# A change to a kernel

A Trainium2 kernel in raw Bass. Each change is traced through the code before it is run; then its result is given, and at the end why.

## The inputs

From the reference program:

~~~python
kernel_name = 'mk_sandwich_d1_jaxref_r8_02bf34'
~~~

The reference program's inputs, by name, type and shape:

~~~text
L0_attn_x: float32 [16, 256, 128]
L0_attn_W_in: float32 [128, 512]
L0_attn_b_in: float32 [512]
L0_attn_conv_w: float32 [256, 1, 4]
L0_attn_conv_b: float32 [256]
L0_attn_W_xp: float32 [256, 32]
L0_attn_b_xp: float32 [32]
L0_attn_W_dt: float32 [256, 256]
L0_attn_b_dt: float32 [256]
L0_attn_A_log: float32 [256, 16]
L0_attn_D_skip: float32 [256]
L0_attn_W_out: float32 [256, 128]
L0_attn_b_out: float32 [128]
L0_attn_alpha: float32 [128]
L0_attn_beta: float32 [128]
L0_ffn_weight: float32 [128, 128]
L0_ffn_bias: float32 [128]
~~~

## The kernel

This version passes the check below. Parts that the changes do not touch are left out, as marked.

~~~python
from contextlib import ExitStack
import concourse.bass as bass
from concourse import mybir
F32 = mybir.dt.float32
BF16 = mybir.dt.bfloat16
I32 = mybir.dt.int32
ALU = mybir.AluOpType
ACT = mybir.ActivationFunctionType
AX_X = mybir.AxisListType.X
ABSMAX = bass.bass_isa.ReduceOp.absmax
P = 128
DM = 128
DI = 256
HALVES = DI // P
DS = 16
TAPS = 4
L = 256
BATCH = 16
PAIR = 2
PAIRS = BATCH // PAIR
TC = L // P
CH = PAIR * TC
TOK = PAIR * L
SG = 2
UNITS = (DS // SG) * PAIR
BANK = 512
EXP_LN_TABLE = 6
SILU_TABLE = 18
WARM_UP = 24
LAG_T, LAG_C, LAG_A = 2, 3, 3
LEAD = 1
DECAYS, DIAGS, STATES, TERMS = 2, 4, 4, 4
SUMS = UNITS - PAIR
LN_EPS = 1e-5
STD_EPS = 1e-6
FP8_MAX = 448.0
EXP_BITS = 0x7F800000
FP8_LEAST = 2.0 ** -6
SOFTPLUS_LINEAR = 40.0
ROUND_AT = 1.5 * 2.0 ** 20
POOL_STEPS = dict(front_root=(3,), front_residual=(12,), sum_states=(4,), back_root=(10, 12, 14))
ACT_STEPS = dict(front_xin=(1, 2), front_silu=(6,), front_xnT=(8,), front_exp=(11,), front_log=(11,), front_uT=(15, 15))
PE_STEPS = dict(front_in=(0, 1, 5, 6), front_transpose=(7,), front_dt=(8, 9), front_bc=(10,), front_ut=(14, 14),
                back_y=(4, 5), back_out=(7,), back_transpose=(15,))
DVE_STEPS = dict(front_stats=(0,), front_conv=(1, 1, 2, 2), front_norm=(3,), front_dt=(8, 9), front_bc=(11,),
                 front_delta=(12,), front_u=(12,), back_y=(4, 5), back_gate=(5,), back_norms=(7, 7, 10, 10, 12, 12, 14), back_amax=(15,),
                 back_h2T=(15,))
def due(steps, name, n):
    return [k for k, unit in enumerate(steps[name]) if unit == n]
class Pair:
    def __init__(self, value, least=None):
        self.v = value
        self.least = value if least is None else least
    def plus(self, k):
        return Pair(self.v + k, self.least + k)
    def after(self, d):
        if isinstance(self.v, int):
            return self.v >= d
        assert self.least >= d
        return True
def nth(pair, per, k):
    return pair.v * per + k
def trailing(pair, par, n, lag):
    if n >= lag:
        return pair, par, n - lag
    if not pair.after(1):
        return None
    return pair.plus(-1), 1 - par, n - lag + UNITS
def build_sandwich(nc, x, W_in, b_in, conv_w, conv_b, W_xp, b_xp, W_dt, b_dt, A_log, D_skip,
                   W_out, b_out, alpha, beta, ffn_w, ffn_b, out):
    ctx = ExitStack()
    with ctx:
        def sb(name, shape, dt=F32):
            return ctx.enter_context(nc.sbuf_tensor(name, shape, dt))
        def ps(name, shape):
            return ctx.enter_context(nc.psum_tensor(name, shape, F32))
        def sem(name):
            return ctx.enter_context(nc.semaphore(name))
# ... lines 79 to 98 left out
        fb_r = sb("fb_r", [P, DM])
        ident = sb("ident", [P, P])
        minus_half = sb("minus_half", [P, CH])
        half = sb("half", [P, CH])
# ... lines 103 to 121 left out
        diag = sb("diag", [P, DIAGS, TC, SG, P])
        state = sb("state", [P, STATES, HALVES, SG, L])
        term = sb("term", [P, TERMS, TC, SG, DI])
        acc = sb("acc", [P, 2, PAIR, TC, SG, DI])
        ysumT = sb("ysumT", [P, CH, DI])
        yv = sb("yv", [P, HALVES, TOK])
        yg = sb("yg", [P, HALVES, TOK])
        res = sb("res", [P, CH * DM])
        nrm = sb("nrm", [P, CH * DM])
        bst = sb("bst", [P, CH, 6])
        bmv = sb("bmv", [P, CH, 2])
        bvar = sb("bvar", [P, CH])
        bstd = sb("bstd", [P, CH])
        bstd2 = sb("bstd2", [P, CH])
        bscale = sb("bscale", [P, CH])
        h2 = sb("h2", [P, CH * DM])
        amax_p = sb("amax_p", [P, PAIRS])
        amax_1 = sb("amax_1", [P, 1])
        wq_amax = sb("wq_amax", [P, 1])
        wq_all = sb("wq_all", [P, 1])
        wq_scale = sb("wq_scale", [P, 4])
        wq_m = sb("wq_m", [P, 3, DM])
        wqT = sb("wqT", [P, DM], BF16)
        x_amax = sb("x_amax", [P, 1])
        x_scale = sb("x_scale", [P, 4])
        xq = sb("xq", [P, 2, TOK], BF16)
        fst = sb("fst", [P, CH, 6])
        fmv = sb("fmv", [P, CH, 2])
        fvar = sb("fvar", [P, CH])
        frstd = sb("frstd", [P, 2, CH])
        fshift = sb("fshift", [P, 2, CH])
        state_flat = state[:, :, :, :, :].rearrange("p r h s t -> p (r h s t)")
        term_flat = term[:, :, :, :, :].rearrange("p r c s t -> p (r c s t)")
        tq, mq, rq, fo = (state_flat[:, 2 * TOK * k:2 * TOK * (k + 1)].rearrange("p (r n) -> p r n", r=2)
                          for k in range(4))
        ff, fn = (term_flat[:, 2 * TOK * k:2 * TOK * (k + 1)].rearrange("p (r n) -> p r n", r=2)
                  for k in range(2))
        drive = ps("drive", [P, 2, HALVES, SG * L])
        hT = ps("hT", [P, TC, SG * DI])
        fbank = ps("fbank", [P, BANK])
        bbank = ps("bbank", [P, BANK])
        dve_waited = sem("dve_waited")
        pool_waited = sem("pool_waited")
        x_first = sem("x_first")
        x_rest = sem("x_rest")
        w_in_loaded = sem("w_in_loaded")
        conv_loaded = sem("conv_loaded")
        wm_loaded = sem("wm_loaded")
        wr_loaded = sem("wr_loaded")
        zeroed = sem("zeroed")
        ident_zero = sem("ident_zero")
        ident_ready = sem("ident_ready")
        consts_ready = sem("consts_ready")
        a_exp_ready = sem("a_exp_ready")
        a_neg_ready = sem("a_neg_ready")
        ln1_stats = sem("ln1_stats")
        ln1_mv = sem("ln1_mv")
        ln1_var = sem("ln1_var")
        ln1_rstd = sem("ln1_rstd")
        xn_ready = sem("xn_ready")
        xnb_ready = sem("xnb_ready")
        xnT_ready = sem("xnT_ready")
        xnT_full = sem("xnT_full")
        front_full = sem("front_full")
        xin_ready = sem("xin_ready")
        conv_tap = sem("conv_tap")
        xc_ready = sem("xc_ready")
        sz_ready = sem("sz_ready")
        dt_ready = sem("dt_ready")
        dt_low = sem("dt_low")
        sp_exp = sem("sp_exp")
        sp_log = sem("sp_log")
        delta_ready = sem("delta_ready")
        u_ready = sem("u_ready")
        bc_ready = sem("bc_ready")
        uT_ready = sem("uT_ready")
        decay_ready = sem("decay_ready")
        diag_ready = sem("diag_ready")
        drive_ready = sem("drive_ready")
        scan_done = sem("scan_done")
        hT_ready = sem("hT_ready")
        term_ready = sem("term_ready")
        sum_done = sem("sum_done")
        ysum_ready = sem("ysum_ready")
        back_full = sem("back_full")
        y_ready = sem("y_ready")
        gated = sem("gated")
        res_ready = sem("res_ready")
        b_step = sem("b_step")
# ... lines 211 to 224 left out
        m_step = sem("m_step")
        r_ready = sem("r_ready")
        xq_ready = sem("xq_ready")
        f_full = sem("f_full")
        f_ready = sem("f_ready")
        f_stats = sem("f_stats")
        f_mv = sem("f_mv")
        f_var = sem("f_var")
        f_rstd = sem("f_rstd")
        f_shift = sem("f_shift")
        f_norm = sem("f_norm")
        f_out = sem("f_out")
        stored = [sem("stored_even"), sem("stored_odd")]
        x_v = x.rearrange("b l d -> (b l) d").rearrange("(k p) d -> p k d", p=P)
        out_v = out.rearrange("b l d -> (b l) d").rearrange("(k p) d -> p k d", p=P)
        x_k = x_all[:, :].rearrange("p (k d) -> p k d", d=DM)
        B_STEPS = 13
        block = ctx.enter_context(nc.Block())
        first_banks = [drive[:, 0, 0, :], drive[:, 0, 1, :], drive[:, 1, 0, :], drive[:, 1, 1, :],
                       fbank[:, :], bbank[:, :], hT[:, 0, :], drive[:, 0, 0, :], drive[:, 0, 1, :]]
        def is_first(pr):
            return isinstance(pr.v, int) and pr.v == 0
        def front_bank(pr, k):
            if is_first(pr):
                return first_banks[k]
            return bbank[:, :] if k == 8 else fbank[:, :]
        def x_bank(early):
            return hT[:, 1, :] if early else fbank[:, :]
        def chunks(t):
            return t.rearrange("p (j d) -> p j d", d=DM)
        def on_chunks(row):
            return row.unsqueeze(1).to_broadcast([P, CH, row.shape[-1]])
        def column(vector):
            return vector.rearrange("(h p) -> p h", p=P)
        def row(vector):
            return vector.rearrange("(a n) -> a n", a=1).to_broadcast([P, vector.shape[0]])
        @block.sync
        def _(sp):
            slow = dict(allow_slow_non_contiguous=True)
            sp.dma_start(x_k[:, 0:CH, :], x_v[:, 0:CH, :]).then_inc(x_first, 16)
            sp.dma_start(w_in[:, :], W_in).then_inc(w_in_loaded, 16)
            sp.dma_start(bin_c[:, :], column(b_in), **slow).then_inc(w_in_loaded, 16)
            sp.dma_start(cw[:, :, :], conv_w.rearrange("(h p) a k -> p h (a k)", p=P)).then_inc(conv_loaded, 16)
            sp.dma_start(cb[:, :], column(conv_b), **slow).then_inc(conv_loaded, 16)
            sp.dma_start(w_dt[:, :, :], W_dt.rearrange("(h p) n -> p h n", p=P)).then_inc(wm_loaded, 16)
            sp.dma_start(bdt[:, :], column(b_dt), **slow).then_inc(wm_loaded, 16)
            sp.dma_start(w_xp[:, :, :], W_xp.rearrange("(h p) n -> p h n", p=P)).then_inc(wm_loaded, 16)
            sp.dma_start(bxp_r[:, :], row(b_xp)).then_inc(wm_loaded, 16)
            sp.dma_start(a_log[:, :, :], A_log.rearrange("(h p) n -> p h n", p=P)).then_inc(wm_loaded, 16)
            sp.dma_start(x_k[:, CH:PAIRS * CH, :], x_v[:, CH:, :]).then_inc(x_rest, 16)
            sp.dma_start(dskip[:, :], column(D_skip), **slow).then_inc(wr_loaded, 16)
            sp.dma_start(w_out[:, :, :], W_out.rearrange("(h p) n -> p h n", p=P)).then_inc(wr_loaded, 16)
            sp.dma_start(bout_r[:, :], row(b_out)).then_inc(wr_loaded, 16)
            sp.dma_start(alpha_r[:, :], row(alpha)).then_inc(wr_loaded, 16)
            sp.dma_start(beta_r[:, :], row(beta)).then_inc(wr_loaded, 16)
            sp.dma_start(fb_r[:, :], row(ffn_b)).then_inc(wr_loaded, 16)
            sp.dma_start(w_ffn[:, :], ffn_w).then_inc(wr_loaded, 16)
            with sp.Fori(0, PAIRS // 2) as i:
                for par in range(2):
                    grp = Pair(i * 2 + par, par)
                    sp.wait_ge(f_out, nth(grp, 1, 1))
                    sp.dma_start(out_v[:, bass.ds(grp.v * CH, CH), :], chunks(fo[:, par, :])).then_inc(stored[par], 16)
            for par in range(2):
                sp.wait_ge(stored[par], 16 * PAIRS // 2)
        @block.gpsimd
        def _(pool):
            pool.memset(ident[:, :], 0.0).then_inc(ident_zero, 1)
            pool.memset(minus_half[:, :], -0.5).then_inc(consts_ready, 1)
            pool.memset(half[:, :], 0.5).then_inc(consts_ready, 1)
            pool.memset(x_all[:, PAIRS * TOK:], 0.0).then_inc(consts_ready, 1)
            pool.wait_ge(ident_zero, 1)
            pool.affine_select(out=ident[:, :], in_=ident[:, :], compare_op=ALU.not_equal, fill=1.0, base=0,
                               pattern=[[-1, P]], channel_multiplier=1).then_inc(ident_ready, 1)
            pool.wait_ge(consts_ready, 3)
            def front_root(pr):
                pool.wait_ge(ln1_var, nth(pr, 1, 1))
                nc.gpsimd.tensor_tensor(rstd1[:, :], var1[:, :], minus_half[:, :], ALU.pow).then_inc(ln1_rstd, 1)
            def front_residual(pr, par):
                pool.wait_ge(xn_ready, nth(pr, 1, 1))
                if pr.after(2):
                    pool.wait_ge(res_ready, nth(pr.plus(-1), 1, 0))
                if not pr.after(1):
                    pool.wait_ge(wr_loaded, 16 * 7)
                nc.gpsimd.tensor_tensor(chunks(xnb[:, par, :]), chunks(xn[:, par, :]), on_chunks(bout_r[:, :]), ALU.add)\
                    .then_inc(xnb_ready, 1)
            def diag_b(pr, par, n):
                g, b = n // PAIR, n % PAIR
                if n == 0:
                    pool.wait_ge(bc_ready, nth(pr, 3, 2))
                old = trailing(pr, par, n, DIAGS)
                if old:
                    pool.wait_ge(drive_ready, nth(old[0], 2 * UNITS, 2 * old[2] + 2))
                pool.sem_inc(pool_waited, 1)
                b_cols = Bt[:, par, g, b, :, :].rearrange("p c s -> p (c s)").unsqueeze(2).to_broadcast([P, TC * SG, P])
# ... lines 319 to 330 left out
            def sum_states(pr, par):
                pool.wait_ge(sum_done, nth(pr, SUMS, SUMS))
                for b in range(PAIR):
                    nc.gpsimd.tensor_tensor(ysumT[:, TC * b:TC * b + TC, :], acc[:, par, b, :, 0, :],
                                            acc[:, par, b, :, 1, :], ALU.add).then_inc(ysum_ready, 1)
            def back_root(pr, k):
                pool.wait_ge(b_var, nth(pr, 3, k + 1))
                nc.gpsimd.tensor_tensor(bstd[:, :], bvar[:, :], (half if k == 0 else minus_half)[:, :], ALU.pow)\
                    .then_inc(b_root, 1)
            def slot(pr, par, front, back, units=UNITS):
                for n in range(units):
                    if units == UNITS and n + LEAD < units:
                        diag_b(pr, par, n + LEAD)
                    elif front:
                        diag_b(pr.plus(1), 1 - par, n + LEAD - units)
                    old = trailing(pr, par, n, LAG_A)
                    if old:
                        add_terms(*old)
                    nxt, npar, prv, ppar = pr.plus(1), 1 - par, pr.plus(-1), 1 - par
                    if front:
                        for _ in due(POOL_STEPS, "front_root", n):
                            front_root(pr.plus(2))
                        for _ in due(POOL_STEPS, "front_residual", n):
                            front_residual(nxt, npar)
                    if back:
                        for _ in due(POOL_STEPS, "sum_states", n):
                            sum_states(prv, ppar)
                        for k in due(POOL_STEPS, "back_root", n):
                            back_root(prv, k)
# ... lines 360 to 365 left out
            nc.gpsimd.partition_all_reduce(wq_all[:, :], wq_amax[:, :], P, ABSMAX).then_inc(wq_global, 1)
            slot(Pair(0), 0, True, False)
            with pool.Fori(0, (PAIRS - 2) // 2) as i:
                for k in range(2):
                    slot(Pair(i * 2 + (1 + k), 1 + k), 1 - k, True, True)
            slot(Pair(PAIRS - 1), 1, False, True)
            slot(Pair(PAIRS), 0, False, False, LAG_A)
            sum_states(Pair(PAIRS - 1), 1)
# ... lines 374 to 377 left out
            def round_up(grp, par):
                pool.wait_ge(t_ready, nth(grp, 1, 1))
                pool.wait_ge(m_step, nth(grp, 2, 2))
                nc.gpsimd.tensor_tensor(rq[:, par, :], tq[:, par, :], mq[:, par, :], ALU.add).then_inc(r_ready, 1)
            def last_root(grp, par):
                pool.wait_ge(f_var, nth(grp, 1, 1))
                nc.gpsimd.tensor_tensor(frstd[:, par, :], fvar[:, :], minus_half[:, :], ALU.pow).then_inc(f_rstd, 1)
            def last_sum(grp, par):
                pool.wait_ge(f_norm, nth(grp, 1, 1))
                if grp.after(2):
                    pool.wait_ge(stored[par], (grp.v - par) * 8)
                nc.gpsimd.tensor_tensor(fo[:, par, :], fn[:, par, :], x_all[:, bass.ds(grp.v * TOK, TOK)], ALU.add)\
                    .then_inc(f_out, 1)
            def tail(grp, par, new=True, old=True):
                if new:
                    round_up(grp, par)
                if old:
                    last_root(grp.plus(-1), 1 - par)
                    last_sum(grp.plus(-1), 1 - par)
# ... lines 397 to 405 left out
        def _(act):
            def front_xnT(pr, early=False):
                act.wait_ge(xnT_full, nth(pr, 1, 1))
                nc.scalar.activation(xnT[:, :], x_bank(early), ACT.Copy).then_inc(xnT_ready, 1)
            def front_xin(pr, h):
                act.wait_ge(front_full, nth(pr, 9, 1 + h))
# ... lines 412 to 415 left out
            def front_silu_x(pr, par):
                act.wait_ge(conv_tap, nth(pr, 2 * TAPS, 2 * TAPS))
                if pr.after(2):
                    act.wait_ge(y_ready, nth(pr.plus(-2), 2, 2))
                nc.scalar.activation(xc[:, par, :, :], cv[:, :, :, :].rearrange("p h b t -> p h (b t)"), ACT.Silu)\
                    .then_inc(xc_ready, 1)
            def front_silu_z(pr, par, h):
                act.wait_ge(front_full, nth(pr, 9, 3 + h))
                if pr.after(2):
                    act.wait_ge(gated, nth(pr.plus(-2), 1, 1))
                nc.scalar.activation(sz[:, par, h, :], front_bank(pr, 2 + h), ACT.Silu,
                                     bias=bin_c[:, HALVES + h:HALVES + h + 1]).then_inc(sz_ready, 1)
            def load_table(table):
                act.add_instruction(mybir.InstLoadActFuncSet(
                    act_func_set_id=table, name=nc.get_next_instruction_name(), engine=act.engine,
                    ins=[], outs=[]))
            def front_exp(pr):
                act.wait_ge(dt_low, nth(pr, 1, 1))
                nc.scalar.activation(dt_e[:, :, :], dt_e[:, :, :], ACT.Exp).then_inc(sp_exp, 1)
            def front_log(pr):
                act.wait_ge(sp_exp, nth(pr, 1, 1))
                nc.scalar.activation(dt_e[:, :, :], dt_e[:, :, :], ACT.Ln, bias=1.0).then_inc(sp_log, 1)
            def front_uT(pr, par, k):
                act.wait_ge(front_full, nth(pr, 9, 8 + k))
                nc.scalar.activation(uT[:, par, 2 * k:2 * k + 2, :],
                                     front_bank(pr, 7 + k).rearrange("p (j d) -> p j d", d=DI), ACT.Copy)\
                    .then_inc(uT_ready, 1)
            def exp_decay(pr, par, g):
                if g == 0:
                    act.wait_ge(delta_ready, nth(pr, 1, 1))
                old = trailing(pr, par, PAIR * g + 1, PAIR * DECAYS)
                if old:
                    act.wait_ge(scan_done, nth(old[0], 2 * UNITS, 2 * old[2] + 2))
                for h in range(HALVES):
                    for s in range(SG):
                        last = nc.scalar.activation(decay[:, g % DECAYS, h, :, s, 1:], delta[:, par, h, :, 1:],
                                                    ACT.Exp, scale=a_neg[:, h, SG * g + s:SG * g + s + 1])
                last.then_inc(decay_ready, 1)
            def scale_c(pr, par, n):
# ... lines 455 to 458 left out
                        act.wait_ge(sum_done, nth(old[0], SUMS, old[2] - PAIR + 1))
                if n == 0:
                    act.wait_ge(bc_ready, nth(pr, 3, 3))
                for c in range(TC):
                    act.wait_ge(hT_ready, nth(pr, 2 * UNITS, 2 * n + c + 1))
                    for s in range(SG):
                        dst = acc[:, par, b, c, s, :] if g == 0 else term[:, n % TERMS, c, s, :]
                        last = nc.scalar.activation(dst, hT[:, c, DI * s:DI * s + DI], ACT.Copy,
                                                    scale=Ct[:, par, TC * b + c, SG * g + s:SG * g + s + 1])
                    last.then_inc(term_ready, 1)
            def slot(pr, par, front, back, units=UNITS):
                for n in range(units):
                    if units == UNITS and n % PAIR == 0 and not (is_first(pr) and n == 0):
                        exp_decay(pr, par, n // PAIR)
                    old = trailing(pr, par, n, LAG_C)
                    if old:
                        scale_c(*old)
                    nxt, npar = pr.plus(1), 1 - par
                    if front:
                        for k in due(ACT_STEPS, "front_xin", n):
                            front_xin(nxt, k)
                        for _ in due(ACT_STEPS, "front_silu", n):
                            front_silu_z(nxt, npar, 0)
                            front_silu_x(nxt, npar)
                            front_silu_z(nxt, npar, 1)
                            load_table(EXP_LN_TABLE)
                        for _ in due(ACT_STEPS, "front_xnT", n):
                            front_xnT(pr.plus(2))
                        for _ in due(ACT_STEPS, "front_exp", n):
                            front_exp(nxt)
                        for _ in due(ACT_STEPS, "front_log", n):
                            front_log(nxt)
                        for k in due(ACT_STEPS, "front_uT", n):
                            front_uT(nxt, npar, k)
            load_table(SILU_TABLE)
            act.wait_ge(zeroed, 2)
            front_xnT(Pair(0), early=True)
            act.wait_ge(w_in_loaded, 16 * 2)
            for h in range(HALVES):
                front_xin(Pair(0), h)
            for h in range(HALVES):
                front_silu_z(Pair(0), 0, h)
            front_silu_x(Pair(0), 0)
            load_table(EXP_LN_TABLE)
            front_xnT(Pair(1), early=True)
            act.wait_ge(wm_loaded, 16 * 5)
            nc.scalar.activation(a_exp[:, :, :], a_log[:, :, :], ACT.Exp).then_inc(a_exp_ready, 1)
            front_exp(Pair(0))
            front_log(Pair(0))
            act.wait_ge(a_neg_ready, 1)
            exp_decay(Pair(0), 0, 0)
            for k in range(2):
                front_uT(Pair(0), 0, k)
            slot(Pair(0), 0, True, False)
            with act.Fori(0, (PAIRS - 2) // 2) as i:
                for k in range(2):
                    slot(Pair(i * 2 + (1 + k), 1 + k), 1 - k, True, True)
            slot(Pair(PAIRS - 1), 1, False, True)
            slot(Pair(PAIRS), 0, False, False, LAG_C)
            def scale_x(grp, par):
                if grp.after(2):
                    act.wait_ge(r_ready, grp.v - 1)
                nc.scalar.activation(tq[:, par, :], h2T[:, bass.ds(grp.v * TOK, TOK)], ACT.Copy,
                                     scale=x_scale[:, 1:2]).then_inc(t_ready, 1)
            def last_norm(grp, par):
                act.wait_ge(f_shift, nth(grp, 1, 1))
                if grp.after(2):
                    act.wait_ge(f_out, grp.v - 1)
                for j in range(CH):
                    last = nc.scalar.activation(fn[:, par, DM * j:DM * j + DM], ff[:, par, DM * j:DM * j + DM],
                                                ACT.Identity, bias=fshift[:, par, j:j + 1],
                                                scale=frstd[:, par, j:j + 1])
                last.then_inc(f_norm, 1)
            def tail(grp, par, new=True, old=True):
                if new:
                    scale_x(grp, par)
                if old:
                    last_norm(grp.plus(-2), par)
            act.wait_ge(xs_step, 3)
            tail(Pair(0), 0, old=False)
            tail(Pair(1), 1, old=False)
            tail(Pair(2), 0)
            tail(Pair(3), 1)
            with act.Fori(2, PAIRS // 2) as i:
                for k in range(2):
                    tail(Pair(i * 2 + k, 4 + k), k)
            tail(Pair(PAIRS), 0, new=False)
            tail(Pair(PAIRS + 1), 1, new=False)
        @block.tensor
        def _(pe):
            front_read = [(xin_ready, 2, 1), (xin_ready, 2, 2), (sz_ready, 2, 1), (sz_ready, 2, 2),
                          (dt_ready, 2, 1), (dt_ready, 2, 2), (bc_ready, 3, 3), (uT_ready, 2, 1), (uT_ready, 2, 2)]
            back_read = [(y_ready, 2, 1), (y_ready, 2, 2), (res_ready, 1, 1), (h2T_ready, 1, 1)]
            def bank_free(reads, pr, k):
                if k and not (reads is front_read and is_first(pr)):
                    signal, per, count = reads[k - 1]
                    pe.wait_ge(signal, nth(pr, per, count))
            def front_transpose(pr, par, free=None, early=False):
                pe.wait_ge(xn_ready, nth(pr, 1, 1))
                if free:
                    pe.wait_ge(*free)
                for j in range(CH):
                    last = nc.tensor.transpose(x_bank(early)[:, P * j:P * j + P], xn[:, par, DM * j:DM * j + DM], ident[:, :])
                last.then_inc(xnT_full, 1)
            def front_in(pr, k):
                if k == 0:
                    pe.wait_ge(xnT_ready, nth(pr, 1, 1))
                    if pr.after(1):
                        pe.wait_ge(uT_ready, nth(pr, 2, 0))
                bank_free(front_read, pr, k)
                nc.tensor.matmul(front_bank(pr, k), w_in[:, P * k:P * k + P], xnT[:, :], start=True, stop=True)\
                    .then_inc(front_full, 1)
            def front_dt(pr, par, m):
                if m == 0:
                    pe.wait_ge(xc_ready, nth(pr, 1, 1))
                if m == 0 and pr.after(1):
                    pe.wait_ge(xnT_ready, nth(pr, 1, 2))
                bank_free(front_read, pr, 4 + m)
                for h in range(HALVES):
                    last = nc.tensor.matmul(front_bank(pr, 4 + m), w_dt[:, h, P * m:P * m + P], xc[:, par, h, :],
                                            start=(h == 0), stop=(h == HALVES - 1))
                last.then_inc(front_full, 1)
            def front_bc(pr, par):
                bank_free(front_read, pr, 6)
                for j in range(CH):
                    for h in range(HALVES):
                        last = nc.tensor.matmul(front_bank(pr, 6)[:, 2 * DS * j:2 * DS * (j + 1)], xc[:, par, h, P * j:P * j + P],
                                                w_xp[:, h, :], start=(h == 0), stop=(h == HALVES - 1))
                last.then_inc(front_full, 1)
            def front_ut(pr, k):
                if k == 0:
                    pe.wait_ge(u_ready, nth(pr, 1, 1))
                if k == 0:
                    bank_free(front_read, pr, 7)
                elif pr.after(2):
                    pe.wait_ge(res_ready, nth(pr.plus(-2), 1, 1))
                dst = front_bank(pr, 7 + k)
                for jj in range(2):
                    j = 2 * k + jj
                    for h in range(HALVES):
                        last = nc.tensor.transpose(dst[:, DI * jj + P * h:DI * jj + P * h + P],
                                                   u[:, h, P * j:P * j + P], ident[:, :])
                last.then_inc(front_full, 1)
            def drive_unit(pr, par, n):
# ... lines 603 to 607 left out
                for h in range(HALVES):
                    if old:
                        pe.wait_ge(scan_done, nth(old[0], 2 * UNITS, 2 * old[2] + h + 1))
                    dst = drive[:, n % 2, h, :].rearrange("p (s t) -> p s t", s=SG)
                    for c in range(TC):
                        last = nc.tensor.matmul(dst[:, :, P * c:P * c + P], uT[:, par, TC * b + c, P * h:P * h + P],
                                                diag[:, n % DIAGS, c, :, :], start=True, stop=True)
                    last.then_inc(drive_ready, 1)
            def transpose_states(pr, par, n):
                pe.wait_ge(scan_done, nth(pr, 2 * UNITS, 2 * n + 2))
                old = trailing(pr, par, n, 1)
                for c in range(TC):
                    if old:
                        pe.wait_ge(term_ready, nth(old[0], 2 * UNITS, 2 * old[2] + c + 1))
                    for s in range(SG):
                        for h in range(HALVES):
                            last = nc.tensor.transpose(hT[:, c, DI * s + P * h:DI * s + P * h + P],
                                                       state[:, n % STATES, h, s, P * c:P * c + P], ident[:, :])
                    last.then_inc(hT_ready, 1)
            def back_y(pr, h):
# ... lines 628 to 630 left out
                for j in range(CH):
                    last = nc.tensor.transpose(bbank[:, P * j:P * j + P], ysumT[:, j, P * h:P * h + P], ident[:, :])
                last.then_inc(back_full, 1)
            def back_out(pr):
                pe.wait_ge(gated, nth(pr, 1, 1))
                bank_free(back_read, pr, 2)
                for j in range(CH):
                    for h in range(HALVES):
                        last = nc.tensor.matmul(bbank[:, DM * j:DM * j + DM], yg[:, h, P * j:P * j + P],
                                                w_out[:, h, :], start=(h == 0), stop=(h == HALVES - 1))
                last.then_inc(back_full, 1)
            def back_transpose(pr, uT_next=True):
                pe.wait_ge(h2_ready, nth(pr, 1, 1))
                bank_free(back_read, pr, 3)
                if uT_next:
                    pe.wait_ge(uT_ready, nth(pr.plus(2), 2, 2))
                for j in range(CH):
                    last = nc.tensor.transpose(bbank[:, P * j:P * j + P], h2[:, DM * j:DM * j + DM], ident[:, :])
                last.then_inc(back_full, 1)
            def slot(pr, par, front, back, units=UNITS):
                for n in range(units):
                    if units == UNITS:
                        drive_unit(pr, par, n)
                    old = trailing(pr, par, n, LAG_T)
                    if old:
                        transpose_states(*old)
                    nxt, npar, prv = pr.plus(1), 1 - par, pr.plus(-1)
                    if front:
                        for k in due(PE_STEPS, "front_in", n):
                            front_in(nxt, k)
                        for _ in due(PE_STEPS, "front_transpose", n):
                            front_transpose(pr.plus(2), par, (sz_ready, nth(nxt, 2, 2)))
                        for m in due(PE_STEPS, "front_dt", n):
                            front_dt(nxt, npar, m)
                        for _ in due(PE_STEPS, "front_bc", n):
                            front_bc(nxt, npar)
                        for k in due(PE_STEPS, "front_ut", n):
                            front_ut(nxt, k)
                    if back:
                        for h in due(PE_STEPS, "back_y", n):
                            back_y(prv, h)
                        for _ in due(PE_STEPS, "back_out", n):
                            back_out(prv)
                        for _ in due(PE_STEPS, "back_transpose", n):
                            back_transpose(prv, front)
            pe.wait_ge(ident_ready, 1)
            for _ in range(WARM_UP):
                last = nc.tensor.transpose(drive[:, 0, 0, 0:P], ident[:, :], ident[:, :])
            front_transpose(Pair(0), 0, early=True)
            pe.wait_ge(w_in_loaded, 16 * 2)
            for k in range(2 * HALVES):
                front_in(Pair(0), k)
            front_transpose(Pair(1), 1, early=True)
            pe.wait_ge(wm_loaded, 16 * 5)
            for m in range(HALVES):
                front_dt(Pair(0), 0, m)
            front_bc(Pair(0), 0)
            pe.wait_ge(dt_ready, 1)
            pe.wait_ge(wr_loaded, 16 * 7)
            nc.tensor.transpose(fbank[:, 0:P], w_ffn[:, :], ident[:, :]).then_inc(wq_full, 1)
            for k in range(2):
                front_ut(Pair(0), k)
            pe.wait_ge(wq_T, 1)
            slot(Pair(0), 0, True, False)
            with pe.Fori(0, (PAIRS - 2) // 2) as i:
                for k in range(2):
                    slot(Pair(i * 2 + (1 + k), 1 + k), 1 - k, True, True)
            slot(Pair(PAIRS - 1), 1, False, True)
            slot(Pair(PAIRS), 0, False, False, LAG_T)
            last_pair = Pair(PAIRS - 1)
            pe.wait_ge(h2T_ready, PAIRS - 1)
            for h in range(HALVES):
                back_y(last_pair, h)
            back_out(last_pair)
            back_transpose(last_pair, False)
            def tail(grp, par):
                pe.wait_ge(xq_ready, nth(grp, 1, 1))
                if grp.after(2):
                    pe.wait_ge(f_ready, grp.v - 1)
                for j in range(CH):
                    last = nc.tensor.matmul(drive[:, par, 0, DM * j:DM * j + DM], xq[:, par, P * j:P * j + P],
                                            wqT[:, :], start=True, stop=True)
                last.then_inc(f_full, 1)
            tail(Pair(0), 0)
            tail(Pair(1), 1)
            with pe.Fori(1, PAIRS // 2) as i:
                for k in range(2):
                    tail(Pair(i * 2 + k, 2 + k), k)
        @block.vector
        def _(dve):
            def front_stats(pr):
                for j in range(CH):
                    nc.vector.bn_stats(st[:, j, :], x_all[:, bass.ds(pr.v * TOK + DM * j, DM)]).then_inc(ln1_stats, 1)
                dve.wait_ge(ln1_stats, nth(pr, CH, CH))
                dve.sem_inc(dve_waited, 1)
                for j in range(CH):
                    nc.vector.bn_aggr(mv[:, j, :], st[:, j, :]).then_inc(ln1_mv, 1)
                dve.wait_ge(ln1_mv, nth(pr, CH, CH))
                nc.vector.tensor_scalar(var1[:, :], mv[:, :, 1], LN_EPS, None, ALU.add).then_inc(ln1_var, 1)
            def front_norm(pr, par):
                dve.wait_ge(ln1_rstd, nth(pr, 1, 1))
                if pr.after(2):
                    dve.wait_ge(xnb_ready, nth(pr.plus(-1), 1, 0))
                for j in range(CH):
                    last = nc.vector.tensor_scalar(xn[:, par, DM * j:DM * j + DM],
                                                   x_all[:, bass.ds(pr.v * TOK + DM * j, DM)],
                                                   mv[:, j, 0:1], rstd1[:, j:j + 1], ALU.subtract, ALU.mult)
                last.then_inc(xn_ready, 1)
            def front_conv(pr, h, taps):
                y = cv[:, h, :, :]
                if taps == 0:
                    dve.wait_ge(xin_ready, nth(pr, 2, h + 1))
                    nc.vector.tensor_scalar(y, xin[:, h, :, 0:L], cw[:, h, 0:1], cb[:, h:h + 1], ALU.mult, ALU.add)\
                        .then_inc(conv_tap, 1)
                for k in ((1,), (2, 3))[taps]:
                    dve.wait_ge(conv_tap, nth(pr, 2 * TAPS, TAPS * h + k))
                    nc.vector.scalar_tensor_tensor(out=y, in0=xin[:, h, :, k:k + L], scalar=cw[:, h, k:k + 1],
                                                   in1=y, op0=ALU.mult, op1=ALU.add).then_inc(conv_tap, 1)
            def front_dt(pr, m):
                dve.wait_ge(front_full, nth(pr, 9, 5 + m))
                nc.vector.tensor_scalar(dt_v[:, m, :], front_bank(pr, 4 + m), bdt[:, m:m + 1], None, ALU.add)\
                    .then_inc(dt_ready, 1)
                if m == HALVES - 1:
                    dve.wait_ge(dt_ready, nth(pr, 2, 2))
                    nc.vector.tensor_scalar(dt_e[:, :, :], dt_v[:, :, :], SOFTPLUS_LINEAR, None, ALU.min)\
                        .then_inc(dt_low, 1)
            def front_bc(pr, par):
                dve.wait_ge(front_full, nth(pr, 9, 7))
                bc = front_bank(pr, 6)[:, 0:CH * 2 * DS].rearrange("p (b c n) -> p b c n", b=PAIR, c=TC)
                bias = bxp_r[:, 0:DS].rearrange("p (g s) -> p g s", s=SG).unsqueeze(1).to_broadcast([P, TC, DS // SG, SG])
                for b in range(PAIR):
                    nc.vector.tensor_tensor(Bt[:, par, :, b, :, :].rearrange("p g c s -> p c g s"),
                                            bc[:, b, :, 0:DS].rearrange("p c (g s) -> p c g s", s=SG), bias, ALU.add)\
                        .then_inc(bc_ready, 1)
                nc.vector.tensor_tensor(Ct[:, par, :, :], bc[:, :, :, DS:].rearrange("p b c n -> p (b c) n"),
                                        on_chunks(bxp_r[:, DS:]), ALU.add).then_inc(bc_ready, 1)
            def front_delta(pr, par):
                dve.wait_ge(sp_log, nth(pr, 1, 1))
                d = delta[:, par, :, :, :].rearrange("p h b t -> p h (b t)")
                nc.vector.tensor_tensor(d, dt_v[:, :, :], dt_e[:, :, :], ALU.max).then_inc(delta_ready, 1)
            def front_u(pr, par):
                dve.wait_ge(delta_ready, nth(pr, 1, 1))
                d = delta[:, par, :, :, :].rearrange("p h b t -> p h (b t)")
                nc.vector.tensor_tensor(u[:, :, :], d, xc[:, par, :, :], ALU.mult).then_inc(u_ready, 1)
            def scan_unit(pr, par, n):
# ... lines 776 to 781 left out
                for h in range(HALVES):
                    dve.wait_ge(drive_ready, nth(pr, 2 * UNITS, 2 * n + h + 1))
                    nc.vector.tensor_tensor_scan(state[:, n % STATES, h, :, :].rearrange("p s t -> p (s t)"),
                                                 decay[:, g % DECAYS, h, b, :, :].rearrange("p s t -> p (s t)"),
                                                 drive[:, n % 2, h, :], 0.0, ALU.mult, ALU.add).then_inc(scan_done, 1)
            def back_y(pr, par, h):
                dve.wait_ge(back_full, nth(pr, 4, h + 1))
                nc.vector.scalar_tensor_tensor(out=yv[:, h, :], in0=xc[:, par, h, :], scalar=dskip[:, h:h + 1],
                                               in1=bbank[:, :], op0=ALU.mult, op1=ALU.add).then_inc(y_ready, 1)
            def back_gate(pr, par):
                dve.wait_ge(y_ready, nth(pr, 2, 2))
                nc.vector.tensor_tensor(yg[:, :, :], yv[:, :, :], sz[:, par, :, :], ALU.mult).then_inc(gated, 1)
            def b_wait(pr, k):
                dve.wait_ge(b_step, nth(pr, B_STEPS, k))
# ... lines 796 to 805 left out
            def normalize(dst, src, rs):
                for j in range(CH):
                    last = nc.vector.tensor_scalar(dst(j), src(j), bmv[:, j, 0:1], rs[:, j:j + 1],
                                                   ALU.subtract, ALU.mult)
                return last
            def part(t):
                return lambda j: t[:, DM * j:DM * j + DM]
            def back_res(pr, par):
                dve.wait_ge(back_full, nth(pr, 4, 3))
                dve.wait_ge(xnb_ready, nth(pr, 1, 1))
                nc.vector.tensor_tensor(res[:, :], bbank[:, :], xnb[:, par, :], ALU.add).then_inc(res_ready, 1)
            def back_spread(pr, par):
                dve.wait_ge(res_ready, nth(pr, 1, 1))
                stats_of(pr, part(res), 0)
                nc.vector.tensor_scalar(bvar[:, :], bmv[:, :, 1], DM / (DM - 1.0), None, ALU.mult).then_inc(b_var, 1)
# ... lines 821 to 833 left out
            def back_block_stats(pr, par):
                b_wait(pr, 7)
                stats_of(pr, part(nrm), 7)
                nc.vector.tensor_scalar(bvar[:, :], bmv[:, :, 1], LN_EPS, None, ALU.add).then_inc(b_var, 1)
# ... lines 838 to 843 left out
            def back_sum_stats(pr, par):
                b_wait(pr, 11)
                dve.sem_inc(dve_waited, 1)
                stats_of(pr, lambda j: x_all[:, bass.ds(pr.v * TOK + DM * j, DM)], 11)
                nc.vector.tensor_scalar(bvar[:, :], bmv[:, :, 1], LN_EPS, None, ALU.add).then_inc(b_var, 1)
            def back_norm(pr, par):
                dve.wait_ge(b_root, nth(pr, 3, 3))
                normalize(part(h2), lambda j: x_all[:, bass.ds(pr.v * TOK + DM * j, DM)], bstd).then_inc(h2_ready, 1)
            NORM_STEPS = (back_res, back_spread, back_block_norm, back_block_stats, back_sum, back_sum_stats,
                          back_norm)
            def back_amax(pr):
                dve.wait_ge(back_full, nth(pr, 4, 4))
                nc.vector.tensor_reduce(amax_p[:, bass.ds(pr.v, 1)], bbank[:, :], AX_X, ALU.max,
                                        apply_absolute_value=True).then_inc(amax_ready, 1)
            def back_h2T(pr):
                nc.vector.tensor_copy(h2T[:, bass.ds(pr.v * TOK, TOK)], bbank[:, :]).then_inc(h2T_ready, 1)
            def slot(pr, par, front, back):
                for n in range(UNITS):
                    scan_unit(pr, par, n)
                    nxt, npar, prv, ppar = pr.plus(1), 1 - par, pr.plus(-1), 1 - par
                    if front:
                        for _ in due(DVE_STEPS, "front_stats", n):
                            front_stats(pr.plus(2))
                        for k in due(DVE_STEPS, "front_conv", n):
                            front_conv(nxt, k // 2, k % 2)
                        for _ in due(DVE_STEPS, "front_norm", n):
                            front_norm(pr.plus(2), par)
                        for m in due(DVE_STEPS, "front_dt", n):
                            front_dt(nxt, m)
                        for _ in due(DVE_STEPS, "front_bc", n):
                            front_bc(nxt, npar)
                        for _ in due(DVE_STEPS, "front_delta", n):
                            front_delta(nxt, npar)
                        for _ in due(DVE_STEPS, "front_u", n):
                            front_u(nxt, npar)
                    if back:
                        for h in due(DVE_STEPS, "back_y", n):
                            back_y(prv, ppar, h)
                        for _ in due(DVE_STEPS, "back_gate", n):
                            back_gate(prv, ppar)
                        for k in due(DVE_STEPS, "back_norms", n):
                            NORM_STEPS[k](prv, ppar)
                        for _ in due(DVE_STEPS, "back_amax", n):
                            back_amax(prv)
                        for _ in due(DVE_STEPS, "back_h2T", n):
                            back_h2T(prv)
            dve.wait_ge(x_first, 16)
            front_stats(Pair(0))
            nc.vector.memset(xin[:, :, :, 0:TAPS - 1], 0.0).then_inc(zeroed, 1)
            nc.vector.memset(decay[:, :, :, :, :, 0:1], 0.0).then_inc(zeroed, 1)
            front_norm(Pair(0), 0)
            dve.wait_ge(conv_loaded, 16 * 2)
            for h in range(HALVES):
                for taps in range(2):
                    front_conv(Pair(0), h, taps)
            dve.wait_ge(x_rest, 16)
            front_stats(Pair(1))
            front_norm(Pair(1), 1)
            dve.wait_ge(wm_loaded, 16 * 5)
            for m in range(HALVES):
                front_dt(Pair(0), m)
            dve.wait_ge(a_exp_ready, 1)
            nc.vector.tensor_scalar(a_neg[:, :, :], a_exp[:, :, :], -1.0, None, ALU.mult).then_inc(a_neg_ready, 1)
            front_bc(Pair(0), 0)
            front_delta(Pair(0), 0)
            front_u(Pair(0), 0)
            dve.wait_ge(consts_ready, 3)
            def fp8_scale(amax, dst, s, k):
                nc.vector.tensor_scalar(dst[:, 0:1], amax[:, :], 1e-12, None, ALU.max).then_inc(s, 1)
                dve.wait_ge(s, k + 1)
                nc.vector.reciprocal(dst[:, 2:3], dst[:, 0:1]).then_inc(s, 1)
                dve.wait_ge(s, k + 2)
                nc.vector.tensor_scalar(dst[:, 1:2], dst[:, 2:3], FP8_MAX, None, ALU.mult).then_inc(s, 1)
                dve.wait_ge(s, k + 3)
            dve.wait_ge(wq_full, 1)
            nc.vector.tensor_copy(w_ffnT[:, :], fbank[:, 0:P]).then_inc(wq_T, 1)
            dve.wait_ge(wq_T, 1)
            nc.vector.tensor_reduce(wq_amax[:, :], w_ffnT[:, :], AX_X, ALU.max, apply_absolute_value=True)\
                .then_inc(wq_local, 1)
            dve.wait_ge(wq_global, 1)
            fp8_scale(wq_all, wq_scale, wq_step, 0)
            t, m, r = wq_m[:, 0, :], wq_m[:, 1, :], wq_m[:, 2, :]
            nc.vector.tensor_scalar(t, w_ffnT[:, :], wq_scale[:, 1:2], None, ALU.mult).then_inc(wq_step, 1)
            dve.wait_ge(wq_step, 4)
            nc.vector.tensor_scalar(m.bitcast(I32), t.bitcast(I32), EXP_BITS, None, ALU.bitwise_and).then_inc(wq_step, 1)
            dve.wait_ge(wq_step, 5)
            nc.vector.tensor_scalar(m, m, FP8_LEAST, ROUND_AT, ALU.max, ALU.mult).then_inc(wq_step, 1)
            dve.wait_ge(wq_step, 6)
            nc.vector.tensor_tensor(r, t, m, ALU.add).then_inc(wq_step, 1)
            dve.wait_ge(wq_step, 7)
            nc.vector.tensor_tensor(wqT[:, :], r, m, ALU.subtract).then_inc(wq_step, 1)
            slot(Pair(0), 0, True, False)
            with dve.Fori(0, (PAIRS - 2) // 2) as i:
                for k in range(2):
                    slot(Pair(i * 2 + (1 + k), 1 + k), 1 - k, True, True)
            slot(Pair(PAIRS - 1), 1, False, True)
            last_pair = Pair(PAIRS - 1)
            for h in range(HALVES):
                back_y(last_pair, 1, h)
            back_gate(last_pair, 1)
            for step in NORM_STEPS:
                step(last_pair, 1)
            back_amax(last_pair)
            back_h2T(last_pair)
            dve.wait_ge(amax_ready, PAIRS)
            nc.vector.tensor_reduce(amax_1[:, :], amax_p[:, :], AX_X, ALU.max).then_inc(x_local, 1)
            dve.wait_ge(x_global, 1)
            fp8_scale(x_amax, x_scale, xs_step, 0)
            nc.vector.tensor_scalar(x_scale[:, 3:4], x_scale[:, 0:1], wq_scale[:, 0:1], 1.0 / FP8_MAX ** 2,
                                    ALU.mult, ALU.mult).then_inc(xs_step, 1)
            dve.wait_ge(xs_step, 4)
            def round_at(grp, par):
                dve.wait_ge(t_ready, nth(grp, 1, 1))
                nc.vector.tensor_scalar(mq[:, par, :].bitcast(I32), tq[:, par, :].bitcast(I32), EXP_BITS, None,
                                        ALU.bitwise_and).then_inc(m_step, 1)
                dve.wait_ge(m_step, nth(grp, 2, 1))
                nc.vector.tensor_scalar(mq[:, par, :], mq[:, par, :], FP8_LEAST, ROUND_AT, ALU.max, ALU.mult)\
                    .then_inc(m_step, 1)
            def rounded(grp, par):
                dve.wait_ge(r_ready, nth(grp, 1, 1))
                if grp.after(2):
                    dve.wait_ge(f_full, grp.v - 1)
                nc.vector.tensor_tensor(xq[:, par, :], rq[:, par, :], mq[:, par, :], ALU.subtract).then_inc(xq_ready, 1)
            def last_stats(grp, par):
                dve.wait_ge(f_full, nth(grp, 1, 1))
                if grp.after(2):
                    dve.wait_ge(f_norm, grp.v - 1)
                nc.vector.scalar_tensor_tensor(out=chunks(ff[:, par, :]), in0=chunks(drive[:, par, 0, :]),
                                               scalar=x_scale[:, 3:4], in1=on_chunks(fb_r[:, :]),
                                               op0=ALU.mult, op1=ALU.add).then_inc(f_ready, 1)
                dve.wait_ge(f_ready, nth(grp, 1, 1))
                for j in range(CH):
                    last = nc.vector.bn_stats(fst[:, j, :], ff[:, par, DM * j:DM * j + DM])
                last.then_inc(f_stats, 1)
                dve.wait_ge(f_stats, nth(grp, 1, 1))
                dve.sem_inc(dve_waited, 1)
# ... lines 980 to 984 left out
            def shift(grp, par):
                dve.wait_ge(f_rstd, nth(grp, 1, 1))
                nc.vector.scalar_tensor_tensor(out=fshift[:, par, :], in0=fmv[:, :, 0], scalar=-1.0,
                                               in1=frstd[:, par, :], op0=ALU.mult, op1=ALU.mult).then_inc(f_shift, 1)
            def tail(grp, par, new=True, old=True):
                if new:
                    round_at(grp, par)
# ... lines 992 to 1005 left out
_INS = ['L0_attn_x', 'L0_attn_W_in', 'L0_attn_b_in', 'L0_attn_conv_w', 'L0_attn_conv_b', 'L0_attn_W_xp',
        'L0_attn_b_xp', 'L0_attn_W_dt', 'L0_attn_b_dt', 'L0_attn_A_log', 'L0_attn_D_skip', 'L0_attn_W_out',
        'L0_attn_b_out', 'L0_attn_alpha', 'L0_attn_beta', 'L0_ffn_weight', 'L0_ffn_bias']
_OUTS = [((BATCH, L, DM), 'float32')]
def kernel(**inputs):
# ... lines 1011 to 1016 left out
    for name in _INS:
        a = _np.ascontiguousarray(inputs[name])
        arrays[f"in_{name}_dram"] = a
        args.append(nc.dram_tensor(f"in_{name}_dram", a.shape, _mybir.dt.from_np(a.dtype), kind="ExternalInput").ap())
    for i, (shape, dtype) in enumerate(_OUTS):
        dt = _mybir.dt.from_np(_np.dtype(dtype))
        args.append(nc.dram_tensor(f"out_{i}_dram", shape, dt, kind="ExternalOutput").ap())
# ... lines 1024 to 1027 left out
~~~

## The check

Each version is built for the chip and then run in the instruction-level simulator with its race detector on. The run must end, and the outputs must be finite and agree with the reference within bounds. A version can fail by a data race, a semaphore race, a deadlock, NaN or inf, wrong values, a read of memory that it has not written, or a refusal by the build. The simulator fills memory that was never written with NaN and refuses most reads of bytes that still belong to an earlier tile.

## Change 1, to the kernel above

~~~diff
--- before.py
+++ after.py
@@ -26,7 +26,6 @@
 BANK = 512
 EXP_LN_TABLE = 6
 SILU_TABLE = 18
-WARM_UP = 24
 LAG_T, LAG_C, LAG_A = 2, 3, 3
 LEAD = 1
 DECAYS, DIAGS, STATES, TERMS = 2, 4, 4, 4
@@ -163,6 +162,7 @@
         dve_waited = sem("dve_waited")
         pool_waited = sem("pool_waited")
         x_first = sem("x_first")
+        x_second = sem("x_second")
         x_rest = sem("x_rest")
         w_in_loaded = sem("w_in_loaded")
         conv_loaded = sem("conv_loaded")
@@ -266,12 +266,13 @@
             sp.dma_start(bin_c[:, :], column(b_in), **slow).then_inc(w_in_loaded, 16)
             sp.dma_start(cw[:, :, :], conv_w.rearrange("(h p) a k -> p h (a k)", p=P)).then_inc(conv_loaded, 16)
             sp.dma_start(cb[:, :], column(conv_b), **slow).then_inc(conv_loaded, 16)
+            sp.dma_start(x_k[:, CH:2 * CH, :], x_v[:, CH:2 * CH, :]).then_inc(x_second, 16)
             sp.dma_start(w_dt[:, :, :], W_dt.rearrange("(h p) n -> p h n", p=P)).then_inc(wm_loaded, 16)
             sp.dma_start(bdt[:, :], column(b_dt), **slow).then_inc(wm_loaded, 16)
             sp.dma_start(w_xp[:, :, :], W_xp.rearrange("(h p) n -> p h n", p=P)).then_inc(wm_loaded, 16)
             sp.dma_start(bxp_r[:, :], row(b_xp)).then_inc(wm_loaded, 16)
             sp.dma_start(a_log[:, :, :], A_log.rearrange("(h p) n -> p h n", p=P)).then_inc(wm_loaded, 16)
-            sp.dma_start(x_k[:, CH:PAIRS * CH, :], x_v[:, CH:, :]).then_inc(x_rest, 16)
+            sp.dma_start(x_k[:, 2 * CH:PAIRS * CH, :], x_v[:, 2 * CH:, :]).then_inc(x_rest, 16)
             sp.dma_start(dskip[:, :], column(D_skip), **slow).then_inc(wr_loaded, 16)
             sp.dma_start(w_out[:, :, :], W_out.rearrange("(h p) n -> p h n", p=P)).then_inc(wr_loaded, 16)
             sp.dma_start(bout_r[:, :], row(b_out)).then_inc(wr_loaded, 16)
@@ -500,11 +501,11 @@
                 front_silu_z(Pair(0), 0, h)
             front_silu_x(Pair(0), 0)
             load_table(EXP_LN_TABLE)
-            front_xnT(Pair(1), early=True)
             act.wait_ge(wm_loaded, 16 * 5)
             nc.scalar.activation(a_exp[:, :, :], a_log[:, :, :], ACT.Exp).then_inc(a_exp_ready, 1)
             front_exp(Pair(0))
             front_log(Pair(0))
+            front_xnT(Pair(1), early=True)
             act.wait_ge(a_neg_ready, 1)
             exp_decay(Pair(0), 0, 0)
             for k in range(2):
@@ -673,21 +674,25 @@
                             back_out(prv)
                         for _ in due(PE_STEPS, "back_transpose", n):
                             back_transpose(prv, front)
+            def keep_warm(bank, count):
+                for _ in range(count):
+                    nc.tensor.transpose(bank[:, 0:P], ident[:, :], ident[:, :])
             pe.wait_ge(ident_ready, 1)
-            for _ in range(WARM_UP):
-                last = nc.tensor.transpose(drive[:, 0, 0, 0:P], ident[:, :], ident[:, :])
+            keep_warm(drive[:, 1, 1, :], 24)
             front_transpose(Pair(0), 0, early=True)
             pe.wait_ge(w_in_loaded, 16 * 2)
             for k in range(2 * HALVES):
                 front_in(Pair(0), k)
-            front_transpose(Pair(1), 1, early=True)
+            keep_warm(hT[:, 1, :], 45)
             pe.wait_ge(wm_loaded, 16 * 5)
             for m in range(HALVES):
                 front_dt(Pair(0), 0, m)
             front_bc(Pair(0), 0)
+            front_transpose(Pair(1), 1, early=True)
             pe.wait_ge(dt_ready, 1)
             pe.wait_ge(wr_loaded, 16 * 7)
             nc.tensor.transpose(fbank[:, 0:P], w_ffn[:, :], ident[:, :]).then_inc(wq_full, 1)
+            keep_warm(drive[:, 1, 1, :], 20)
             for k in range(2):
                 front_ut(Pair(0), k)
             pe.wait_ge(wq_T, 1)
@@ -896,14 +901,14 @@
             for h in range(HALVES):
                 for taps in range(2):
                     front_conv(Pair(0), h, taps)
-            dve.wait_ge(x_rest, 16)
+            dve.wait_ge(x_second, 16)
             front_stats(Pair(1))
-            front_norm(Pair(1), 1)
             dve.wait_ge(wm_loaded, 16 * 5)
             for m in range(HALVES):
                 front_dt(Pair(0), m)
             dve.wait_ge(a_exp_ready, 1)
             nc.vector.tensor_scalar(a_neg[:, :, :], a_exp[:, :, :], -1.0, None, ALU.mult).then_inc(a_neg_ready, 1)
+            front_norm(Pair(1), 1)
             front_bc(Pair(0), 0)
             front_delta(Pair(0), 0)
             front_u(Pair(0), 0)
@@ -932,6 +937,7 @@
             nc.vector.tensor_tensor(r, t, m, ALU.add).then_inc(wq_step, 1)
             dve.wait_ge(wq_step, 7)
             nc.vector.tensor_tensor(wqT[:, :], r, m, ALU.subtract).then_inc(wq_step, 1)
+            dve.wait_ge(x_rest, 16)
             slot(Pair(0), 0, True, False)
             with dve.Fori(0, (PAIRS - 2) // 2) as i:
                 for k in range(2):
~~~

### Trace

1. The diff in order.
 - The constant `WARM_UP` goes.
 - New semaphore `x_second`.
 - The x load of chunks 4..31 is split into chunks 4..7 (`x_second`) and 8..31 (`x_rest`).
 - ACT: `front_xnT(Pair(1), early=True)` moves behind `front_log(Pair(0))`.
 - PE: the 24 warm-up transposes move from bank `drive[:,0,0]` to `drive[:,1,1]`. 45 new ones go to `hT[:,1]`. `front_transpose(Pair(1), 1)` moves behind `front_bc`. 20 new ones go to `drive[:,1,1]` behind the `w_ffn` transpose.
 - DVE: `front_stats(Pair(1))` waits on `x_second`. `front_norm(Pair(1), 1)` moves behind `a_neg`. The `x_rest` wait moves to just before `slot(Pair(0))`.

2. The DMA split. CH = 2*2 = 4, TOK = 512 and PAIRS*CH = 32. The first load fills chunks 0..3 (columns 0..511), the second 4..7 (512..1023), the third 8..31 (1024..4095). On the DRAM side 16*256/128 = 32 chunks, so `x_v[:, 2 * CH:, :]` has 24, matching `x_k[:, 2*CH:32]`. There is no gap or overlap, and the Pool memset starts at column 4096. Each semaphore receives one DMA of 16 and is waited at 16, which is the full count that the Trainium skill's DMA page says marks all data landed.

3. Can a reader of x_all run before its DMA? `front_stats(Pair(1))` reads columns 512..1023 after `x_second` reaches 16, and `front_norm(Pair(1))` follows on the same queue. `front_stats(Pair(2))` is the first printed reader from column 1024. It sits in slot 0 at n=0, behind `dve.wait_ge(x_rest, 16)`. Pool's `last_sum` reads x_all behind `f_norm`, a chain that passes through DVE work after both waits. `back_sum` is left out, but back stages start only in the Fori slots, after both waits. Nothing reads early.

4. The first 24 transposes into `drive[:,1,1,0:128]`. `ident` is ready through `ident_ready`. The next writer is `front_in(Pair(0), 3)`, also on PE, whose matmuls complete in program order. ACT reads the bank only after `front_full` >= 4. The warm-ups increment nothing. No conflict.

5. The 45 transposes into `hT[:,1]`. Could ACT still be reading that bank for pair 0? `front_xnT(Pair(0), early=True)` reads it and raises `xnT_ready` to 1. `front_in(Pair(0), 0)` already made PE wait `pe.wait_ge(xnT_ready, 1)`, and the 45 follow it, so the read has ended. The pair-1 read waits `xnT_full` >= 2, raised by `front_transpose(Pair(1))`, after all 45. The x result is written after them, so warm-up data cannot survive in it: j = 0..3 covers all 512 columns.

6. The 20 transposes into `drive[:,1,1]`. That bank held z half 1 of pair 0, read by `front_silu_z(Pair(0), 0, 1)`. No wait on `sz_ready` is printed before the warm-ups; is the read ordered? PE passed `front_dt(Pair(0), 0, 0)`, which waits `xc_ready` >= 1. ACT raises it in `front_silu_x`, issued after both `front_silu_z`. The skill's PSUM page calls the ScalarE queue strict FIFO; that alone speaks of issue, but the same engine's `last.then_inc(term_ready, 1)` in `scale_c` likewise covers earlier ACT reads of a PSUM bank that PE then rewrites. The silu_x instruction also carries a later completion than the z read ahead of it in that pipeline. The next user is the `drive_unit` of unit 1, on PE, and DVE's scan waits `drive_ready`. The z values are already in `sz`. The bank is free.

7. Do warm-ups disturb accumulation bits? A transpose with first_mm semantics clears bits across its bank. Open groups at each place: none. `front_dt` and `front_bc` close their h = 0,1 pairs before the next call, and the `w_ffn` result lies in `fbank`. No partial sum is lost.

8. The moved ACT copy. It overwrites `xnT`, which `front_in(Pair(0), 0..3)` reads. It waits `xnT_full` >= 2, whose transpose is issued after those four matmuls, and matmuls complete in order; the write follows the reads. The PE reader of the new data, `front_in(Pair(1), 0)` at n=0 of slot 0, waits `xnT_ready` >= 2. That wait also matters for `hT[:,1]`: `transpose_states` of unit 0 writes that bank at n=2 (LAG_T = 2), so after the copy has read it. This closes the later-copy hazard.

9. The moved DVE norm. `mv`, `var1` and `rstd1` stay live longer. Between `front_stats(Pair(1))` and the norm stand `front_dt` (writes `dt_v`, `dt_e`) and `a_neg`; neither touches them. Pool's `rstd1` for pair 1 waits `ln1_var` >= 2, issued after norm 0. The next overwrite of `mv` is in `front_stats(Pair(2))`, behind DVE's wait for `ln1_stats` >= 12, raised by `bn_stats` instructions issued after the norm, and the Pool root for pair 2 waits `ln1_var` >= 3. The norm waits `ln1_rstd` >= 2 and reads `mv` behind `ln1_mv` >= 8.

10. A deadlock in the prologue? Run it:
 - PE does x transpose 0, `front_in` 0..3, the warm-ups, waits `wm_loaded` 80 and `xc_ready` 1. ACT reaches silu_x with DVE's `conv_tap` 8, needing only conv work already issued.
 - PE `front_dt` raises `front_full` to 5 and 6, `front_bc` to 7.
 - DVE `front_dt` consumes 5 and 6, raising `dt_low`. ACT's a_exp needs only `wm_loaded`; then exp and log run.
 - DVE a_neg, then norm 1 raises `xn_ready` to 2. PE transpose 1 raises `xnT_full` to 2, ACT copies, waits `a_neg_ready` (already 1), then exp_decay for `delta_ready`.
 - DVE `front_bc` needs 7, delta needs `sp_log`, u raises `u_ready`. DVE then waits `wq_full`, which PE raises after `dt_ready` and `wr_loaded` 112. PE `front_ut` has `u_ready`; PE then waits `wq_T`, which DVE raises. ACT takes `front_full` 8 and 9.
 No cycle appears.

11. Pool's prologue is partly left out. Norm 1 already stood before `front_bc` in DVE order, and now only `front_dt` and a_neg precede it additionally. Those need nothing from Pool beyond what conv already needed, so whatever Pool does ahead of root 1 gets at least as much from DVE as before.

12. Operands and build. Warm-ups are fp32 128x128 transposes into PSUM at partition 0, within one bank, from SBUF. Slicing `bank[:, 0:P]` matches the 2-D view. `WARM_UP` has no printed use left. About ninety semaphores stay below the 256 on the core, of which some are reserved. `fbank` is still protected by `dt_ready` >= 1 before the `w_ffn` transpose, and `front_in(Pair(1), 0)` follows `wq_T`. ACT Copy is filler in every table set.

13. Weighing. No printed line leaves an access unordered or a wait unmet. The riskiest new access is the second keep_warm on `drive[:,1,1]`, closed by `xc_ready` >= 1 in `front_dt` following both z activations on ACT; next comes `hT[:,1]`, closed by `xnT_ready`. The forecast is that the version passes.

Verdict before the run: it passes the check (chance of passing: 95 in 100).

### Result

The version passed the check.

## Why change 1 passed

A near version failed with a data race:

~~~text
PsumBankConflict: PSUM bank conflict (core 0): Activation READ(hT) and the earlier PE WRITE(hT) both use PSUM bank 5, partitions 0-31, and nothing orders them: the earlier instruction is PE instruction #112 and engine Activation is only synchronized with PE instructions through #93.
Prior Instruction I-1945 :  PE Matmult out=[dt.float32@hT_set+512:[[1024, 128], [1, 128]]] in=[dt.float32@ident_set:[[128, 128], [1, 128]], dt.float32@ident_set:[[128, 128], [1, 128]]] start_tensor_calc=True stop_tensor_calc=True is_transpose=True tile_size=(128, 128) tile_position=(0, 0) 
[cut]
~~~

From that version to this one:

~~~diff
--- before.py
+++ after.py
@@ -27,5 +27,4 @@
 EXP_LN_TABLE = 6
 SILU_TABLE = 18
-WARM_UP = 24
 LAG_T, LAG_C, LAG_A = 2, 3, 3
 LEAD = 1
@@ -676,14 +675,14 @@
                         for _ in due(PE_STEPS, "back_transpose", n):
                             back_transpose(prv, front)
-            def keep_warm(count):
+            def keep_warm(bank, count):
                 for _ in range(count):
-                    nc.tensor.transpose(hT[:, 1, 0:P], ident[:, :], ident[:, :])
+                    nc.tensor.transpose(bank[:, 0:P], ident[:, :], ident[:, :])
             pe.wait_ge(ident_ready, 1)
-            keep_warm(WARM_UP)
+            keep_warm(drive[:, 1, 1, :], 24)
             front_transpose(Pair(0), 0, early=True)
             pe.wait_ge(w_in_loaded, 16 * 2)
             for k in range(2 * HALVES):
                 front_in(Pair(0), k)
-            keep_warm(45)
+            keep_warm(hT[:, 1, :], 45)
             pe.wait_ge(wm_loaded, 16 * 5)
             for m in range(HALVES):
@@ -694,5 +693,5 @@
             pe.wait_ge(wr_loaded, 16 * 7)
             nc.tensor.transpose(fbank[:, 0:P], w_ffn[:, :], ident[:, :]).then_inc(wq_full, 1)
-            keep_warm(20)
+            keep_warm(drive[:, 1, 1, :], 20)
             for k in range(2):
                 front_ut(Pair(0), k)
~~~

The easiest place to break is the 20 extra transposes behind the `w_ffn` transpose. They signal nothing, and ACT reads in the prologue can still be running.

The near version sent them to `hT[:, 1, 0:P]`. That is the bank `front_transpose(Pair(1), 1, early=True)` has just filled for ACT's `front_xnT(Pair(1), early=True)`, which waits only for `xnT_full` >= 2. Counting PE transposes and matmuls from 1 gives 24+4+4+45+4+8+4 = 93, exactly the point the message says ACT is synchronized through. The `w_ffn` transpose is 94 and the extras are 95 to 114, so #112 is the eighteenth of them. Its output, `hT_set+512`, is `hT[:,1]`.

Here they go to `drive[:, 1, 1, :]`. That bank's last reader is `front_silu_z(Pair(0), 0, 1)`. ACT issues it before `front_silu_x`, whose `xc_ready` PE awaits in `front_dt`. The Trainium skill's PSUM page calls ScalarE's queue strict FIFO.

The 45 transposes may stay in `hT[:,1]`: `front_in(Pair(0), 0)` has waited for `xnT_ready` >= 1, and the pair-1 read waits for a transpose issued after them.

The deciding rule, from the message and the PSUM page, is that two engines' accesses to one bank and quadrant must be ordered. The harm of the near version on a chip is not run.

The trace in hindsight. The forecast was right. Step 6 decided it, with step 5 for the 45 transposes. Step 12 is false: "About ninety semaphores". The printed code has 63 including `x_second`, and with at most one on each of the 14 left-out lines the total is at most 77. In step 6 the `scale_c` comparison adds nothing; the strict FIFO queue and the `xc_ready` wait carry it. Step 11 rested on partly left-out Pool lines, the claim about `back_sum` in step 3 on a body that is left out, and the claim about `drive_unit` in step 6 on a partly left-out body; `transpose_states`, used in step 8, is printed in full. The pass settles, for the simulator, that the prologue has no deadlock and no race found there.

To carry over. When warm-up matmuls that signal nothing are added, check for each call which engine last reads the target bank and whether PE has already waited on that read, or on a later compute instruction of that FIFO engine. A bank safe at one call may hold live data at the next.
